# A change to a kernel

A Trainium2 kernel in raw Bass. Each change is traced through the code before it is run; then its result is given, and at the end why.

## The inputs

From the reference program:

~~~python
kernel_name = 'mk_flamingo_gated_d1_seqx_r8_9ce867'
~~~

The reference program's inputs, by name, type and shape:

~~~text
x: float32 [16, 64, 128]
ctx_1024: float32 [16, 64, 128]
mask_BxS2_bf0: bool [16, 64]
g_xattn: float32 [1]
g_ffn: float32 [1]
L0_xattn_Wq: float32 [128, 128]
L0_xattn_bq: float32 [128]
L0_xattn_Wkv: float32 [128, 256]
L0_xattn_bkv: float32 [256]
L0_xattn_Wout: float32 [128, 128]
L0_xattn_bout: float32 [128]
L0_ffn_router_w: float32 [128, 8]
L0_ffn_router_b: float32 [8]
L0_ffn_w_c_fc: float32 [8, 128, 512]
L0_ffn_b_c_fc: float32 [8, 1, 512]
L0_ffn_w_gate: float32 [8, 128, 512]
L0_ffn_b_gate: float32 [8, 1, 512]
L0_ffn_w_c_proj: float32 [8, 512, 128]
L0_ffn_b_c_proj: float32 [8, 1, 128]
~~~

## The kernel

This version passes the check below. Parts that the changes do not touch are left out, as marked.

~~~python
from contextlib import ExitStack
import concourse.bass as bass
from concourse import mybir
F32 = mybir.dt.float32
BF16 = mybir.dt.bfloat16
U8 = mybir.dt.uint8
U32 = mybir.dt.uint32
ALU = mybir.AluOpType
ACT = mybir.ActivationFunctionType
AX_X = mybir.AxisListType.X
EPS = 1e-5
MASKED = -1.0e30
LOAD_FACTOR = 1.2
TOP_K = 2
def gated_attention_moe(nc, x, ctx_in, mask, g_xattn, g_ffn, wq, bq, wkv, bkv, wout, bout,
                        router_w, router_b, w_fc, b_fc, w_gate, b_gate, w_proj, b_proj, out):
    B, T, C = x.shape
    E = router_w.shape[1]
    F = w_fc.shape[2]
    H = 16
    D = C // H
    CAP = int(LOAD_FACTOR * TOP_K * T // E)
    P = 2 * T
    NP = B // 2
    HALF = C // 2
    HH = H // 2
    FC = F // 128
    SLOTS = 2 * CAP
    PS = E * SLOTS
    ES = B * CAP
    GROUPS = [(0, 3), (3, 3), (6, 2)]
    GW = 3 * SLOTS
    SCALE = float(D) ** -0.5
    assert P == 128 and C == 128 and D == 8 and NP == 8 and E == 8
    with ExitStack() as stack:
        def sb(name, shape, dt=F32):
            return stack.enter_context(nc.sbuf_tensor(name, shape, dt))
        def ps(name, shape):
            return stack.enter_context(nc.psum_tensor(name, shape, F32))
        def sem(name):
            return stack.enter_context(nc.semaphore(name))
# ... lines 42 to 60 left out
        rb_bc = sb("rb_bc", [P, E])
        mask_nat = sb("mask_nat", [P, NP, T], U8)
        mask_u8 = sb("mask_u8", [64, NP, T], U8)
        penalty = sb("penalty", [64, NP, T], BF16)
        batch_row = sb("batch_row", [64, P], BF16)
# ... lines 66 to 78 left out
        before = sb("before", [P, P], BF16)
# ... lines 80 to 93 left out
        qbd = sb("qbd", [P, 2, NP, 2, T])
# ... lines 95 to 108 left out
        lg = sb("lg", [P, NP, E])
        mx = sb("mx", [P, NP, 8])
        ix = sb("ix", [P, NP, 8], U32)
# ... lines 112 to 128 left out
        oT = kflat[:, 3 * NP * P:3 * NP * (P + GW)].rearrange("p (g n w) -> p g n w", g=3, n=NP)
        xe = vbd[:, 0:E * NP * SLOTS].rearrange("p (e n s) -> p e n s", e=E, n=NP)
        hs = sb("hs", [128, 2, ES])
        hg = sb("hg", [128, 2, ES])
        z = sb("z", [128, 3, ES])
        osl = sb("osl", [128, 2, 4, C])
        fin = c_sb
        pS = [ps(f"pS{r}", [128, 1024]) for r in range(2)]
        pT2 = ps("pT2", [128, 1024])
        p6 = ps("p6", [128, 512])
        p7 = ps("p7", [128, 512])
        OS_PS = [pT2[:, 512:1024]] * 5 + [pS[0][:, 0:512]]
        LATE = 5
        BANKS = [pS[0][:, 0:512], pS[0][:, 512:1024], pS[1][:, 0:512], pS[1][:, 512:1024]]
        X2T_PS = [p6[:, 2 * P:3 * P]] * LATE + [BANKS[p % 2][:, 0:P] for p in range(LATE, NP)]
        LG_PS = [p7[:, C:C + E]] * LATE + [BANKS[2][:, k * E:(k + 1) * E] for k in range(NP - LATE)]
        O_PS = [p6[:, 0:2 * P]] * (NP - 1) + [BANKS[3][:, 0:2 * P]]
        Y_PS = [p7[:, 0:C]] * (NP - 1) + [BANKS[2][:, 0:C]]
        IDLE = pT2[:, 512:1024]
        COUNT_PS = [pT2[:, 0:512], BANKS[0]]
        XE_PS = [pT2[:, 0:512], BANKS[3], p6[:, :], p7[:, :], BANKS[1], BANKS[2], BANKS[0], BANKS[3]]
        ld_x = [sem(f"ld_x{h}") for h in range(2)]
        ld_ctx = [sem(f"ld_ctx{h}") for h in range(2)]
        ld_wq = sem("ld_wq")
        ld_wkv = sem("ld_wkv")
        ld_bias = sem("ld_bias")
        ld_gate = sem("ld_gate")
        ld_mask = sem("ld_mask")
        ld_wout = sem("ld_wout")
        ld_router = sem("ld_router")
        bT_ps = sem("bT_ps")
        bT_ready = sem("bT_ready")
        ld_exp = [sem(f"ld_exp{e}") for e in range(E)]
        st_out = sem("st_out")
        pool_chain = sem("pool_chain")
        dve_chain = sem("dve_chain")
        c_ident = sem("c_ident")
        c_head = sem("c_head")
# ... lines 167 to 190 left out
        s_ps = sem("s_ps")
        shifted = sem("shifted")
# ... lines 193 to 197 left out
        lg_read = sem("lg_read")
# ... lines 199 to 202 left out
        pT_ps = sem("pT_ps")
# ... lines 204 to 207 left out
        x2_ready = sem("x2_ready")
        xb_ready = sem("xb_ready")
        tg_ready = sem("tg_ready")
        xn2_ready = sem("xn2_ready")
        rstd2_late = sem("rstd2_late")
        xn2_late = sem("xn2_late")
        x2T_ps = sem("x2T_ps")
        x2T_ready = sem("x2T_ready")
        lg_ps = sem("lg_ps")
# ... lines 217 to 239 left out
        XH = NP // 2
        ks_v = ks[:, :].rearrange("p (f g x) -> p f g x", f=2, g=2)
        kbd_v = kbd[:, :, :].rearrange("p h (f g x) -> p h f g x", f=2, g=2)
        def row(v):
            return v.rearrange("(o c) -> o c", o=1)
        def link(eng, chain, count, ins):
            count[0] += 1
            ins.then_inc(chain, 1)
            eng.wait_ge(chain, count[0])
        block = stack.enter_context(nc.Block())
        @block.sync
        def _(sp):
# ... lines 252 to 267 left out
            sp.dma_start(wout_sb[:, :], wout).then_inc(ld_wout, 16)
            sp.dma_start(bout_bc[:, :], row(bout).broadcast_to([P, C])).then_inc(ld_gate, 16)
            sp.dma_start(gx[:, :], row(g_xattn).broadcast_to([P, 1])).then_inc(ld_gate, 16)
            sp.dma_start(gf[:, :], row(g_ffn).broadcast_to([P, 1])).then_inc(ld_gate, 16)
            sp.dma_start(rw_sb[:, :], router_w).then_inc(ld_router, 16)
            sp.dma_start(rb_bc[:, :], row(router_b).broadcast_to([P, E])).then_inc(ld_router, 16)
            for e in range(E):
                sp.dma_start(wfc_sb[:, e, :], w_fc[e]).then_inc(ld_exp[e], 16)
# ... lines 276 to 282 left out
        def _(pool):
            n = [0]
            g = nc.gpsimd
            def then(ins):
                link(pool, pool_chain, n, ins)
            then(g.memset(ident[:, :], 0.0))
# ... lines 289 to 297 left out
            g.memset(mhalf[:, :], -0.5).then_inc(c_head, 1)
            g.memset(vbd[:, 0:B * HH * 16], 0.0).then_inc(c_zero, 1)
            for h in range(2):
                lo, hi = h * XH, (h + 1) * XH
                pool.wait_ge(var_ready, h + 1)
                then(g.tensor_scalar(veps[:, lo:hi], mv[:, lo:hi, 1], EPS, None, ALU.add))
                g.tensor_tensor(rstd[:, lo:hi], veps[:, lo:hi], mhalf[:, lo:hi], ALU.pow).then_inc(rstd_ready, 1)
            g.memset(vbd[:, B * HH * 16:], 0.0).then_inc(c_zero, 1)
            then(g.memset(batch_row[:, :], 0.0))
            g.memset(batch_row[0:1, 0:T], 1.0).then_inc(c_pair, 1)
            pool.wait_ge(c_pair, 1)
            g.memset(batch_row[32:33, T:P], 1.0).then_inc(c_pair, 1)
            pool.wait_ge(c_pair, 2)
            then(g.memset(ones_q[:, :, :], 0.0))
# ... lines 312 to 322 left out
            then(g.memset(before[:, :], 1.0))
            then(g.affine_select(out=before[:, :], in_=before[:, :], compare_op=ALU.is_gt, fill=0.0,
                                 base=0, pattern=[[1, P]], channel_multiplier=-1))
            g.memset(before[0:T, T:P], 0.0).then_inc(c_route, 1)
            pool.wait_ge(c_route, 1)
            then(g.memset(same[:, :], 1.0))
            g.memset(same[0:T, T:P], 0.0).then_inc(c_route, 1)
            pool.wait_ge(c_route, 2)
            g.memset(same[T:P, 0:T], 0.0).then_inc(c_route, 1)
            pool.wait_ge(c_route, 3)
            g.iota(iota_e[:, :], [[1, E]], base=0, channel_multiplier=0,
                   allow_small_or_imprecise_dtypes=True).then_inc(c_route, 1)
            g.iota(iota_s[:, :], [[1, CAP]], base=1, channel_multiplier=0,
                   allow_small_or_imprecise_dtypes=True).then_inc(c_route, 1)
            pool.wait_ge(bias_y_ready, 1)
            pool.wait_ge(tg_ready, 1)
            then(g.tensor_scalar(tb[:, :], bias_y[:, :], tgx[:, 0:1], None, ALU.mult))
            g.tensor_tensor(xb[:, :, :], xt[:, :, :], tb[:, :].unsqueeze(1).broadcast_to([P, NP, C]),
                            ALU.add).then_inc(xb_ready, 1)
            g.memset(disp[:, :, :], 0.0).then_inc(disp_zero, 1)
            g.memset(coll[:, :, :], 0.0).then_inc(disp_zero, 1)
            for p in range(NP):
                pool.wait_ge(x2_stats, p + 1)
                then(g.tensor_scalar(veps2[:, p:p + 1], mv2[:, p, 1:2], EPS, None, ALU.add))
                power = g.tensor_tensor(rstd2[:, p:p + 1], veps2[:, p:p + 1], mhalf[:, p:p + 1], ALU.pow)
                if p < LATE:
                    then(power)
                    g.tensor_scalar(xn2[:, p, :], x2[:, p, :], mv2[:, p, 0:1], rstd2[:, p:p + 1],
                                    ALU.subtract, ALU.mult).then_inc(xn2_ready, 1)
                else:
                    power.then_inc(rstd2_late, 1)
            for a in range(2):
                pool.wait_ge(slot_ready, a + 1)
                q = slice(64 * a, 64 * a + 64)
                cv = coll[q, :, :].rearrange("p n (e a s) -> p (n e) a s", a=2, s=CAP)[:, :, a, :]
                pv = pw[q, :, :].rearrange("p n e -> p (n e)").unsqueeze(2).broadcast_to([T, NP * E, CAP])
                g.tensor_tensor(cv, cv, pv, ALU.mult).then_inc(coll_ready, 1)
                pool.wait_ge(coll_ready, a + 1)
        @block.tensor
        def _(pe):
            mm = nc.tensor.matmul
            def keep_busy(bank, times):
                for _ in range(times):
                    mm(bank[:, 0:128], ident[:, :], ident[:, :], start=True, stop=True)
            pe.wait_ge(c_ident, 1)
            keep_busy(BANKS[1], 7)
            for h in range(2):
                pe.wait_ge(ld_ctx[h], 16)
                for j in range(XH):
                    last = nc.tensor.transpose(pT2[:, 512 * h + 128 * j:512 * h + 128 * j + 128],
                                               c_sb[:, h * XH + j, :], ident[:, :])
                last.then_inc(cT_ps, 1)
                keep_busy(BANKS[1], 2)
            pe.wait_ge(cT_ready, 2)
            pe.wait_ge(ld_wkv, 16)
            cTv = cT[:, :].rearrange("c (n a j) -> c a n j", a=2, j=T)
            for f in range(2):
                for a in range(2):
                    last = mm(BANKS[2 + f][64 * a:64 * a + 64, :], wkv_sb[:, HALF * f:HALF * f + HALF],
                              cTv[:, a], start=True, stop=True, tile_position=(0, 64 * a))
                last.then_inc(k_ps, 1)
            pe.wait_ge(ld_bias, 16 * 6)
            nc.tensor.transpose(BANKS[0][:, 0:77], b_rows[:, :], ident[0:77, 0:77]).then_inc(bT_ps, 1)
            for h in range(2):
                pe.wait_ge(xn_ready, h + 1)
                for j in range(XH):
                    last = nc.tensor.transpose(pT2[:, 512 * h + 128 * j:512 * h + 128 * j + 128],
                                               xn[:, h * XH + j, :], ident[:, :])
                last.then_inc(xT_ps, 1)
            keep_busy(BANKS[1], 2)
            pe.wait_ge(xT_ready, 2)
            pe.wait_ge(ld_wq, 16)
            xTv = xnT[:, :].rearrange("c (n a j) -> c a n j", a=2, j=T)
            for f in range(2):
                for a in range(2):
                    last = mm((p6, p7)[f][64 * a:64 * a + 64, :], wq_sb[:, HALF * f:HALF * f + HALF],
                              xTv[:, a], start=True, stop=True, tile_position=(0, 64 * a))
                last.then_inc(q_ps, 1)
            kv = kbd[:, :, :].rearrange("p h (f n j) -> p f n h j", f=2, n=NP)
            def scores(p):
                if p >= 2:
                    pe.wait_ge(shifted, p - 1)
                if p == NP // 2:
                    pe.wait_ge(qbd_ready_dve, 4)
                    pe.wait_ge(qbd_ready_act, 4)
                    pe.wait_ge(kbd_ready_act, 7)
                    pe.wait_ge(kbd_ready_pool, 4)
                for f in range(2):
                    bank = pS[p % 2][:, 512 * f:512 * f + 512]
                    mm(bank, batch_row[:, :], penalty[:, p, :].unsqueeze(1).broadcast_to([64, HH, T]),
                       start=True, stop=False)
                    last = mm(bank, qbd[:, f, p, :, :].rearrange("p a i -> p (a i)"), kv[:, f, p],
                              start=False, stop=True)
                last.then_inc(s_ps, 1)
            def transpose_probs(p):
                pe.wait_ge(exped, p + 1)
                for h in range(2):
                    if p == 0:
                        pe.wait_ge(v_ready, 8)
                    else:
                        pe.wait_ge(pT_ready, 2 * (p - 1) + h + 1)
                    for m in range(4 * h, 4 * h + 4):
                        last = nc.tensor.transpose(
                            pT2[:, 128 * m:128 * m + 128],
                            pm[:, p % 2, 2 * m:2 * m + 2, :].rearrange("p h j -> p (h j)"), ident[:, :])
                    last.then_inc(pT_ps, 1)
            def weighted_values(p):
                pe.wait_ge(pT_ready, 2 * (p + 1))
# ... lines 431 to 436 left out
                for a in range(2):
                    for q in range(2):
                        for r in range(4):
                            at = (2 * p + a) * 256 + 64 * r + 32 * q
                            m = 2 * r + q
                            last = mm(O_PS[p][32 * r:32 * r + 32, a * T:(a + 1) * T], vbd[:, at:at + 32],
                                      pT[:, p % 2, m * 128 + a * T:m * 128 + (a + 1) * T],
                                      start=(q == 0), stop=(q == 1), tile_position=(0, 32 * r))
                for q in range(2):
                    for r in range(4):
                        m = 2 * r + q
                        last = mm(O_PS[p][32 * r:32 * r + 32, P:2 * P], ones_q[:, q, :],
                                  pT[:, p % 2, m * 128:m * 128 + 128],
                                  start=(q == 0), stop=(q == 1), tile_position=(0, 32 * r))
                last.then_inc(o_ps, 1)
            def turn_x2(p):
                if p < LATE:
                    pe.wait_ge(aT_ready, p + 3)
                    pe.wait_ge(xn2_ready, p + 1)
                else:
                    if p >= LATE + 2:
                        pe.wait_ge(x2T_ready, p - 1)
                    pe.wait_ge(xn2_late, p + 1 - LATE)
                nc.tensor.transpose(X2T_PS[p], xn2[:, p, :], ident[:, :]).then_inc(x2T_ps, 1)
            def logits(p):
                pe.wait_ge(x2T_ready, p + 1)
                if p < LATE:
                    pe.wait_ge(x2_ready, p + 3)
                else:
                    pe.wait_ge(x2_ready, NP)
                if 1 <= p < LATE:
                    pe.wait_ge(lg_read, p)
                mm(LG_PS[p], xn2T[:, p, :], rw_sb[:, :], start=True, stop=True).then_inc(lg_ps, 1)
            def project(p):
                pe.wait_ge(aT_ready, p + 1)
                if 1 <= p < NP - 1:
                    pe.wait_ge(x2_ready, p)
                if 3 <= p < NP - 1:
                    pe.wait_ge(lg_read, p - 2)
                mm(Y_PS[p], aT[:, p % 2, :], wout_sb[:, :], start=True, stop=True).then_inc(y_ps, 1)
            def values(t):
                for b in range(8 * t, 8 * t + 8):
                    for s in range(2):
                        last = mm(pT2[64 * s:64 * s + 64, b * 64:b * 64 + 64],
                                  cT[:, b * T:(b + 1) * T], wv[:, s], start=True, stop=True,
                                  tile_position=(0, 64 * s))
                last.then_inc(v_ps, 1)
            wv = wkv_sb[:, C:2 * C].rearrange("c (m s d) -> c s m d", s=2, d=D)
            values(0)
            pe.wait_ge(c_pair, 2)
            pe.wait_ge(pen_ready, 2)
            pe.wait_ge(bT_ready, 1)
            pe.wait_ge(qbd_ready_dve, 2)
            pe.wait_ge(qbd_ready_act, 2)
            pe.wait_ge(kbd_ready_act, 3)
            pe.wait_ge(kbd_ready_dve, 5)
            scores(0)
            values(1)
            scores(1)
            pe.wait_ge(qbd_ready_act, 4)
            pe.wait_ge(bvm_ready, 1)
            pe.wait_ge(ld_wout, 16)
            mm(p7[:, 0:C], bvm[:, :], wout_sb[:, :], start=True, stop=True).then_inc(bvy_ps, 1)
            pe.wait_ge(c_quarter, 4)
            pe.wait_ge(ld_router, 32)
            for p in range(NP + 1):
                if p >= 6:
                    logits(p - 6)
                if p >= NP - 1:
                    keep_busy(BANKS[1], 2)
                if 1 <= p < NP - 1:
                    scores(p + 1)
                if p >= 1:
                    transpose_probs(p - 1)
                if p >= 3:
                    if p == 3:
                        pe.wait_ge(bias_y_ready, 1)
                    project(p - 3)
                if p >= 5:
                    turn_x2(p - 5)
                if p == NP:
                    keep_busy(BANKS[1], 2)
                if p >= 2:
                    weighted_values(p - 2)
            logits(3)
            weighted_values(NP - 1)
            keep_busy(IDLE, 2)
            project(NP - 2)
            turn_x2(4)
            keep_busy(IDLE, 2)
            project(NP - 1)
            logits(4)
            def counts(g):
                pe.wait_ge(oh_ready, 2 * g + 2)
                pe.wait_ge(c_route, 5)
                first, second = (oh[:, k, g * XH:(g + 1) * XH, :].rearrange("p n e -> p (n e)") for k in range(2))
                w = XH * E
                mm(COUNT_PS[g][:, 0:w], before[:, :], first, start=True, stop=True)
                mm(COUNT_PS[g][:, w:2 * w], before[:, :], second, start=True, stop=False)
                mm(COUNT_PS[g][:, w:2 * w], same[:, :], first, start=False, stop=True).then_inc(pos_ps, 1)
            def dispatch(n):
                pe.wait_ge(disp_ready, (2, 2, 2, 2, 4, 4, 6, 6)[n])
                if n == NP - 1:
                    pe.wait_ge(xe_ready_act, 2)
                mm(XE_PS[n][:, 0:PS], xn2[:, n, :], disp[:, n, :], start=True, stop=True).then_inc(xe_ps, 1)
            turn_x2(5)
            keep_busy(IDLE, 2)
            turn_x2(6)
            counts(0)
            keep_busy(IDLE, 2)
            turn_x2(7)
            keep_busy(IDLE, 2)
            for p in range(LATE, NP):
                logits(p)
            for n in range(XH):
                dispatch(n)
            keep_busy(IDLE, 2)
            counts(1)
            keep_busy(IDLE, 2)
            for n in range(XH, NP):
                dispatch(n)
            keep_busy(IDLE, 3)
            def up(m):
                e, c = divmod(m, FC)
                if m < 2:
                    pe.wait_ge(xe_ready_act, 6)
                    pe.wait_ge(xe_ready_dve, 2)
                else:
                    pe.wait_ge(u_ready, m - 1)
                if c == 0:
                    pe.wait_ge(ld_exp[e], 48)
                rhs = xe[:, e, :, :].rearrange("c n s -> c (n s)")
                mm(pS[m % 2][:, 0:ES], wfc_sb[:, e, 128 * c:128 * c + 128], rhs, start=True, stop=True)
                mm(pS[m % 2][:, 512:512 + ES], wg_sb[:, e, 128 * c:128 * c + 128], rhs,
                   start=True, stop=True).then_inc(hg_ps, 1)
            def down(m):
                e, c = divmod(m, FC)
                pe.wait_ge(z_ready, m + 1)
                if c == 0 and e >= 1:
                    pe.wait_ge(oT_ready, e)
                last = mm(pT2[:, 0:ES], wp_sb[:, e, c, :], z[:, m % 3, :], start=(c == 0), stop=(c == FC - 1))
                if c == FC - 1:
                    last.then_inc(f_ps, 1)
            def turn_coll(i):
                gr, h = divmod(i, 2)
                e0, ne = GROUPS[gr]
                w = ne * SLOTS
                if i >= 1:
                    pe.wait_ge(collT_ready, i)
                for j in range(4):
                    last = nc.tensor.transpose(pT2[0:w, 512 + 128 * j:512 + 128 * j + 128],
                                               coll[:, 4 * h + j, e0 * SLOTS:e0 * SLOTS + w], ident[:, :])
                last.then_inc(cT2_ps, 1)
            def turn_out(i):
                gr, h = divmod(i, 2)
                e0, ne = GROUPS[gr]
                w = ne * SLOTS
                pe.wait_ge(collT_ready, 6)
                if 1 <= i < 5:
                    pe.wait_ge(os_ready, i)
                pe.wait_ge(oT_ready, e0 + ne)
                for j in range(4):
                    last = nc.tensor.transpose(OS_PS[i][0:w, 128 * j:128 * j + 128],
                                               oT[:, gr, 4 * h + j, 0:w], ident[:, :])
                last.then_inc(os_ps, 1)
            def collect(i):
                gr, h = divmod(i, 2)
                w = GROUPS[gr][1] * SLOTS
                pe.wait_ge(os_ready, i + 1)
                for j in range(4):
                    last = mm((p6, p7)[h][:, 128 * j:128 * j + 128], collT[0:w, gr, 4 * h + j, :],
                              osl[0:w, i % 2, j, :], start=(gr == 0 and j == 0), stop=(gr == 2),
                              skip_group_check=True)
                last.then_inc(yf_ps, 1)
            M = E * FC
            extra = {10: lambda: (pe.wait_ge(coll_ready, 2), turn_coll(0)), 11: lambda: turn_coll(1),
# ... lines 613 to 629 left out
        def _(act):
# ... lines 631 to 641 left out
            act.wait_ge(bT_ps, 1)
            sc.activation(bT[:, :], BANKS[0][:, 0:77], ACT.Copy).then_inc(bT_ready, 1)
            act.wait_ge(bT_ready, 1)
            act.wait_ge(k_ps, 1)
            sc.activation(ks[:, 0:512], BANKS[2], ACT.Identity, bias=bk_sb[:, 0:1]).then_inc(k_ready, 1)
            act.wait_ge(xT_ps, 2)
            sc.activation(xnT[:, 512:1024], pT2[:, 512:1024], ACT.Copy).then_inc(xT_ready, 1)
# ... lines 649 to 672 left out
            def later_keys(h):
                sc.activation(kbd_v[:, h, :, 1, :], ks_v[:, :, 1, :], ACT.Copy, scale=hmask[:, h:h + 1]
                              ).then_inc(kbd_ready_act, 1)
# ... lines 676 to 678 left out
            def exps(p):
                act.wait_ge(shifted, p + 1)
                sc.activation(pm[:, p % 2, :, :], pm[:, p % 2, :, :], ACT.Exp).then_inc(exped, 1)
            def x2T_out(p):
                act.wait_ge(x2T_ps, p + 1)
                sc.activation(xn2T[:, p, :], X2T_PS[p], ACT.Copy).then_inc(x2T_ready, 1)
            def probs_out(p):
                if p >= 2:
                    act.wait_ge(o_ps, p - 1)
                for h in range(2):
                    act.wait_ge(pT_ps, 2 * p + h + 1)
                    sc.activation(pT[:, p % 2, 512 * h:512 * h + 512], pT2[:, 512 * h:512 * h + 512],
                                  ACT.Copy).then_inc(pT_ready, 1)
# ... lines 692 to 701 left out
            def slots_in(n):
                act.wait_ge(xe_ps, n + 1)
                sc.activation(xe[:, :, n, :], XE_PS[n][:, 0:PS].rearrange("c (e s) -> c e s", e=E),
                              ACT.Copy).then_inc(xe_ready_act, 1)
# ... lines 706 to 713 left out
            def hidden(m):
                e, c = divmod(m, FC)
                act.wait_ge(hg_ps, m + 1)
                if m >= 2:
                    act.wait_ge(u_ready, m - 1)
                sc.activation(hs[:, m % 2, :], pS[m % 2][:, 0:ES], ACT.Identity,
                              bias=bfc_sb[:, e, c:c + 1]).then_inc(h_ready, 1)
            def silu(m):
                act.wait_ge(u_ready, m + 1)
                sc.activation(z[:, m % 3, :], hg[:, m % 2, :], ACT.Silu).then_inc(z_ready, 1)
            def expert_out(e):
                gr = min(e // 3, 2)
                k = e - GROUPS[gr][0]
                act.wait_ge(f_ps, e + 1)
                sc.activation(oT[:, gr, :, k * SLOTS:(k + 1) * SLOTS],
                              pT2[:, 0:ES].rearrange("c (n s) -> c n s", n=NP), ACT.Identity,
                              bias=bp_sb[:, e:e + 1]).then_inc(oT_ready, 1)
            M = E * FC
# ... lines 732 to 739 left out
        def _(dve):
            v = nc.vector
            n = [0]
            def then(ins):
                link(dve, dve_chain, n, ins)
            def norm_stats(src, st, m_v, k):
                then(v.bn_stats(st[:, k, :], src[:, k, :]))
                return v.bn_aggr(m_v[:, k, :], st[:, k, :])
            v.memset(penalty[:, :, :], 0.0).then_inc(dve_chain, 1)
            n[0] += 1
            v.memset(qbd[:, :, :, :, :], 0.0).then_inc(qbd_zero, 1)
            for h in range(2):
                dve.wait_ge(ld_x[h], 16)
                for k in range(h * XH, (h + 1) * XH):
                    v.bn_stats(stats[:, k, :], x_sb[:, k, :]).then_inc(dve_chain, 1)
                n[0] += XH
                dve.wait_ge(dve_chain, n[0])
                for k in range(h * XH, (h + 1) * XH):
                    last = v.bn_aggr(mv[:, k, :], stats[:, k, :])
                    if k < (h + 1) * XH - 1:
                        last.then_inc(dve_chain, 1)
                        n[0] += 1
                last.then_inc(var_ready, 1)
            for h in range(2):
                dve.wait_ge(rstd_ready, h + 1)
                for k in range(h * XH, (h + 1) * XH):
                    last = v.tensor_scalar(xn[:, k, :], x_sb[:, k, :], mv[:, k, 0:1], rstd[:, k:k + 1],
                                           ALU.subtract, ALU.mult)
                last.then_inc(xn_ready, 1)
            dve.wait_ge(bT_ready, 1)
            v.tensor_scalar(bqs[:, :], bq_sb, SCALE, None, ALU.mult).then_inc(bqs_ready, 1)
            dve.wait_ge(k_ps, 2)
            v.tensor_scalar(ks[:, 512:1024], BANKS[3], bk_sb[:, 1:2], None, ALU.add).then_inc(k_ready, 1)
            dve.wait_ge(xT_ps, 1)
            v.tensor_copy(xnT[:, 0:512], pT2[:, 0:512]).then_inc(xT_ready, 1)
# ... lines 775 to 785 left out
            for h in range(2):
                for a in range(2):
                    q = slice(64 * a, 64 * a + 64)
                    v.tensor_scalar(qbd[q, 0, h * XH:h * XH + XH, a, :],
                                    p6[q, 256 * h:256 * h + 256].rearrange("p (n i) -> p n i", n=XH),
                                    bq_sb[q, 0:1], SCALE, ALU.add, ALU.mult).then_inc(qbd_ready_dve, 1)
            v.tensor_copy(bvm[:, :], bv_sb.broadcast_to([C, P])).then_inc(bvm_ready, 1)
            then(v.tensor_reduce(nmask[:, :], mask_nat[:, :, :], AX_X, ALU.add))
            then(v.tensor_scalar(live[:, :], nmask[:, :], -1.0, float(T), ALU.mult, ALU.add))
            then(v.reciprocal(rlive[:, :], live[:, :]))
            then(v.tensor_tensor(nmask[:, :], live[:, :], rlive[:, :], ALU.mult))
            v.tensor_tensor(nanfix[:, :], nmask[:, :], nmask[:, :], ALU.subtract).then_inc(nan_ready, 1)
            def shift(p):
                dve.wait_ge(s_ps, p + 1)
                sv = pS[p % 2][:, :].rearrange("p (h j) -> p h j", h=H)
                then(v.tensor_reduce(negmax[:, p, :], sv, AX_X, ALU.max, negate=True))
                if p >= 2:
                    dve.wait_ge(pT_ps, 2 * (p - 1))
                v.tensor_tensor(pm[:, p % 2, :, :], sv, negmax[:, p, :].unsqueeze(2).broadcast_to([P, H, T]),
                                ALU.add).then_inc(shifted, 1)
            def attention_out(p):
                dve.wait_ge(o_ps, p + 1)
                then(v.reciprocal(rden[:, p % 2, :], O_PS[p][:, P:2 * P]))
                if p >= 2:
                    dve.wait_ge(y_ps, p - 1)
                v.tensor_tensor(aT[:, p % 2, :], O_PS[p][:, 0:P], rden[:, p % 2, :], ALU.mult).then_inc(aT_ready, 1)
            def normalise_late(p):
                dve.wait_ge(rstd2_late, p + 1 - LATE)
                v.tensor_scalar(xn2[:, p, :], x2[:, p, :], mv2[:, p, 0:1], rstd2[:, p:p + 1],
                                ALU.subtract, ALU.mult).then_inc(xn2_late, 1)
            def best(p):
                if p == 0:
                    dve.wait_ge(ld_router, 32)
                dve.wait_ge(lg_ps, p + 1)
                v.tensor_tensor(lg[:, p, :], LG_PS[p], rb_bc[:, :], ALU.add).then_inc(lg_read, 1)
                dve.wait_ge(lg_read, p + 1)
                then(v.max(mx[:, p, :], lg[:, p, :]))
                v.max_index(ix[:, p, :], mx[:, p, :], lg[:, p, :]).then_inc(dve_chain, 1)
                n[0] += 1
            def residual(p):
                if p == 0:
                    dve.wait_ge(xb_ready, 1)
                    dve.wait_ge(tg_ready, 2)
                dve.wait_ge(y_ps, p + 1)
                v.scalar_tensor_tensor(out=x2[:, p, :], in0=Y_PS[p], scalar=tgx[:, 0:1], in1=xb[:, p, :],
                                       op0=ALU.mult, op1=ALU.add).then_inc(x2_ready, 1)
                dve.wait_ge(x2_ready, p + 1)
                norm_stats(x2, stats2, mv2, p).then_inc(x2_stats, 1)
            for p in range(NP + 1):
                if p >= 6:
                    best(p - 6)
                if p < NP:
                    shift(p)
                if p == 1:
                    dve.wait_ge(bvy_ps, 1)
                    dve.wait_ge(ld_gate, 48)
                    v.tensor_tensor(bias_y[:, :], p7[:, 0:C], bout_bc[:, :], ALU.add).then_inc(bias_y_ready, 1)
                if p >= 3:
                    residual(p - 3)
                if p >= 2:
                    attention_out(p - 2)
            def best_late():
                pairs = slice(LATE, NP)
                dve.wait_ge(lg_ps, NP)
                v.tensor_tensor(lg[:, pairs, :], BANKS[2][:, 0:(NP - LATE) * E].rearrange("p (n e) -> p n e", e=E),
                                rb_bc[:, :].unsqueeze(1).broadcast_to([P, NP - LATE, E]), ALU.add
                                ).then_inc(lg_read, 1)
                dve.wait_ge(lg_read, LATE + 1)
                for p in range(LATE, NP):
                    v.max(mx[:, p, :], lg[:, p, :]).then_inc(dve_chain, 1)
                n[0] += NP - LATE
                dve.wait_ge(dve_chain, n[0])
                for p in range(LATE, NP):
                    v.max_index(ix[:, p, :], mx[:, p, :], lg[:, p, :]).then_inc(dve_chain, 1)
                n[0] += NP - LATE
            def choices(g):
                pairs = slice(g * XH, (g + 1) * XH)
                dve.wait_ge(dve_chain, n[0])
                dve.wait_ge(c_route, 5)
                then(v.tensor_copy(idf[:, :, pairs].rearrange("p k n -> p n k"), ix[:, pairs, 0:2]))
                for k in range(2):
                    v.tensor_tensor(oh[:, k, pairs, :], iota_e[:, :].unsqueeze(1).broadcast_to([P, XH, E]),
                                    idf[:, k, pairs].unsqueeze(2).broadcast_to([P, XH, E]), ALU.is_equal
                                    ).then_inc(oh_ready, 1)
            def places(g):
                pairs = slice(g * XH, (g + 1) * XH)
                w = XH * E
                dve.wait_ge(pos_ps, g + 1)
                dve.wait_ge(oh_ready, 2 * g + 2)
                for k, pos in ((0, pos0), (1, pos1)):
                    v.scalar_tensor_tensor(out=pos[:, pairs, :].rearrange("p n e -> p (n e)"),
                                           in0=COUNT_PS[g][:, k * w:(k + 1) * w], scalar=1.0,
                                           in1=oh[:, k, pairs, :].rearrange("p n e -> p (n e)"),
                                           op0=ALU.add, op1=ALU.mult).then_inc(dve_chain, 1)
                n[0] += 2
                dve.wait_ge(dve_chain, n[0])
                then(v.tensor_tensor(slot[:, pairs, :], pos0[:, pairs, :], pos1[:, pairs, :], ALU.add))
            def dispatching(lo, hi, a):
                q = slice(64 * a, 64 * a + 64)
                dvw = disp[q, lo:hi, :].rearrange("p n (e a s) -> p (n e) a s", a=2, s=CAP)
                v.tensor_tensor(dvw[:, :, a, :],
                                slot[q, lo:hi, :].rearrange("p n e -> p (n e)").unsqueeze(2)
                                .broadcast_to([T, (hi - lo) * E, CAP]),
                                iota_s[q, :].unsqueeze(1).broadcast_to([T, (hi - lo) * E, CAP]), ALU.is_equal
                                ).then_inc(disp_ready, 1)
            best(3)
            attention_out(NP - 1)
            residual(NP - 2)
            choices(0)
            residual(NP - 1)
            normalise_late(5)
            normalise_late(6)
            places(0)
            best(4)
            dve.wait_ge(disp_zero, 2)
            dispatching(0, XH, 0)
            normalise_late(7)
            dispatching(0, XH, 1)
            best_late()
            choices(1)
            v.tensor_tensor(dl[:, :], mx[:, :, 1], mx[:, :, 0], ALU.subtract).then_inc(dl_ready, 1)
            places(1)
            for lo in (XH, XH + 2):
                for a in range(2):
                    dispatching(lo, lo + 2, a)
            for i in (5, 7):
                dve.wait_ge(xe_ps, i + 1)
                v.tensor_copy(xe[:, :, i, :], XE_PS[i][:, 0:PS].rearrange("c (e s) -> c e s", e=E)
                              ).then_inc(xe_ready_dve, 1)
            def gate(m):
                e, c = divmod(m, FC)
                dve.wait_ge(h_ready, m + 1)
                if m >= 2:
                    dve.wait_ge(z_ready, m - 1)
                v.scalar_tensor_tensor(out=hg[:, m % 2, :], in0=pS[m % 2][:, 512:512 + ES],
                                       scalar=bg_sb[:, e, c:c + 1], in1=hs[:, m % 2, :],
                                       op0=ALU.add, op1=ALU.mult).then_inc(u_ready, 1)
            def coll_out(i):
                gr, h = divmod(i, 2)
                w = GROUPS[gr][1] * SLOTS
                dve.wait_ge(cT2_ps, i + 1)
                v.tensor_copy(collT[0:w, gr, 4 * h:4 * h + 4, :].rearrange("s n t -> s (n t)"),
                              pT2[0:w, 512:1024]).then_inc(collT_ready, 1)
            def slots_out(i):
                gr, h = divmod(i, 2)
                w = GROUPS[gr][1] * SLOTS
                dve.wait_ge(os_ps, i + 1)
                if i >= 2:
                    dve.wait_ge(yf_ps, i - 1)
                v.tensor_copy(osl[0:w, i % 2, :, :].rearrange("s n c -> s (n c)"),
                              OS_PS[i][0:w, :]).then_inc(os_ready, 1)
            def weights():
# ... lines 938 to 941 left out
                for k, w in ((0, pw0), (1, pw1)):
                    v.tensor_tensor(w[:, :, :], oh[:, k, :, :],
                                    pr[:, k, :].unsqueeze(2).broadcast_to([P, NP, E]), ALU.mult
                                    ).then_inc(dve_chain, 1)
                v.tensor_scalar(slotc[:, :, :], slot[:, :, :], float(CAP), None, ALU.min).then_inc(dve_chain, 1)
                n[0] += 3
                dve.wait_ge(dve_chain, n[0])
                then(v.tensor_tensor(pw[:, :, :], pw0[:, :, :], pw1[:, :, :], ALU.add))
            def reads_of(a):
                q = slice(64 * a, 64 * a + 64)
                cv = coll[q, :, :].rearrange("p n (e a s) -> p (n e) a s", a=2, s=CAP)[:, :, a, :]
                v.tensor_tensor(cv, slotc[q, :, :].rearrange("p n e -> p (n e)").unsqueeze(2)
                                .broadcast_to([T, NP * E, CAP]),
                                iota_s[q, :].unsqueeze(1).broadcast_to([T, NP * E, CAP]), ALU.is_equal
                                ).then_inc(slot_ready, 1)
            M = E * FC
# ... lines 958 to 970 left out
            for h in range(2):
                dve.wait_ge(yf_ps, 5 + h)
                v.scalar_tensor_tensor(out=fin[:, 4 * h:4 * h + 4, :].rearrange("p n c -> p (n c)"),
                                       in0=(p6, p7)[h][:, :], scalar=tgf[:, 0:1],
                                       in1=x2[:, 4 * h:4 * h + 4, :].rearrange("p n c -> p (n c)"),
                                       op0=ALU.mult, op1=ALU.add).then_inc(fin_ready, 1)
_INS = ["x", "ctx_1024", "mask_BxS2_bf0", "g_xattn", "g_ffn", "L0_xattn_Wq", "L0_xattn_bq", "L0_xattn_Wkv",
        "L0_xattn_bkv", "L0_xattn_Wout", "L0_xattn_bout", "L0_ffn_router_w", "L0_ffn_router_b",
        "L0_ffn_w_c_fc", "L0_ffn_b_c_fc", "L0_ffn_w_gate", "L0_ffn_b_gate", "L0_ffn_w_c_proj",
        "L0_ffn_b_c_proj"]
_OUTS = [((16, 64, 128), "float32")]
def kernel(**inputs):
# ... lines 983 to 988 left out
    for name in _INS:
        a = _np.ascontiguousarray(inputs[name])
        arrays[f"in_{name}_dram"] = a
        args.append(nc.dram_tensor(f"in_{name}_dram", a.shape, _mybir.dt.from_np(a.dtype), kind="ExternalInput").ap())
    for i, (shape, dtype) in enumerate(_OUTS):
        dt = _mybir.dt.from_np(_np.dtype(dtype))
        args.append(nc.dram_tensor(f"out_{i}_dram", shape, dt, kind="ExternalOutput").ap())
# ... lines 996 to 1000 left out
~~~

## The check

Each version is built for the chip and then run in the instruction-level simulator with its race detector on. The run must end, and the outputs must be finite and agree with the reference within bounds. A version can fail by a data race, a semaphore race, a deadlock, NaN or inf, wrong values, a read of memory that it has not written, or a refusal by the build. The simulator fills memory that was never written with NaN and refuses most reads of bytes that still belong to an earlier tile.

## Change 1, to the kernel above

~~~diff
--- before.py
+++ after.py
@@ -138,10 +138,12 @@
         p6 = ps("p6", [128, 512])
         p7 = ps("p7", [128, 512])
         OS_PS = [pT2[:, 512:1024]] * 5 + [pS[0][:, 0:512]]
-        LATE = 5
+        LATE = 4
+        DVE_NORM = 5
         BANKS = [pS[0][:, 0:512], pS[0][:, 512:1024], pS[1][:, 0:512], pS[1][:, 512:1024]]
         X2T_PS = [p6[:, 2 * P:3 * P]] * LATE + [BANKS[p % 2][:, 0:P] for p in range(LATE, NP)]
-        LG_PS = [p7[:, C:C + E]] * LATE + [BANKS[2][:, k * E:(k + 1) * E] for k in range(NP - LATE)]
+        LG_PS = [(p7[:, C + p * E:C + (p + 1) * E] if p < LATE else BANKS[2][:, (p - LATE) * E:(p - LATE + 1) * E])
+                 for p in range(NP)]
         O_PS = [p6[:, 0:2 * P]] * (NP - 1) + [BANKS[3][:, 0:2 * P]]
         Y_PS = [p7[:, 0:C]] * (NP - 1) + [BANKS[2][:, 0:C]]
         IDLE = pT2[:, 512:1024]
@@ -345,7 +347,7 @@
                 pool.wait_ge(x2_stats, p + 1)
                 then(g.tensor_scalar(veps2[:, p:p + 1], mv2[:, p, 1:2], EPS, None, ALU.add))
                 power = g.tensor_tensor(rstd2[:, p:p + 1], veps2[:, p:p + 1], mhalf[:, p:p + 1], ALU.pow)
-                if p < LATE:
+                if p < DVE_NORM:
                     then(power)
                     g.tensor_scalar(xn2[:, p, :], x2[:, p, :], mv2[:, p, 0:1], rstd2[:, p:p + 1],
                                     ALU.subtract, ALU.mult).then_inc(xn2_ready, 1)
@@ -399,21 +401,21 @@
                               xTv[:, a], start=True, stop=True, tile_position=(0, 64 * a))
                 last.then_inc(q_ps, 1)
             kv = kbd[:, :, :].rearrange("p h (f n j) -> p f n h j", f=2, n=NP)
-            def scores(p):
-                if p >= 2:
+            def scores(p, f):
+                if p >= 2 and f == 0:
                     pe.wait_ge(shifted, p - 1)
-                if p == NP // 2:
+                if p == NP // 2 and f == 0:
                     pe.wait_ge(qbd_ready_dve, 4)
                     pe.wait_ge(qbd_ready_act, 4)
                     pe.wait_ge(kbd_ready_act, 7)
                     pe.wait_ge(kbd_ready_pool, 4)
-                for f in range(2):
-                    bank = pS[p % 2][:, 512 * f:512 * f + 512]
-                    mm(bank, batch_row[:, :], penalty[:, p, :].unsqueeze(1).broadcast_to([64, HH, T]),
-                       start=True, stop=False)
-                    last = mm(bank, qbd[:, f, p, :, :].rearrange("p a i -> p (a i)"), kv[:, f, p],
-                              start=False, stop=True)
-                last.then_inc(s_ps, 1)
+                bank = pS[p % 2][:, 512 * f:512 * f + 512]
+                mm(bank, batch_row[:, :], penalty[:, p, :].unsqueeze(1).broadcast_to([64, HH, T]),
+                   start=True, stop=False)
+                last = mm(bank, qbd[:, f, p, :, :].rearrange("p a i -> p (a i)"), kv[:, f, p],
+                          start=False, stop=True)
+                if f == 1:
+                    last.then_inc(s_ps, 1)
             def transpose_probs(p):
                 pe.wait_ge(exped, p + 1)
                 for h in range(2):
@@ -456,23 +458,21 @@
                 else:
                     if p >= LATE + 2:
                         pe.wait_ge(x2T_ready, p - 1)
-                    pe.wait_ge(xn2_late, p + 1 - LATE)
+                    if p < DVE_NORM:
+                        pe.wait_ge(xn2_ready, p + 1)
+                    else:
+                        pe.wait_ge(xn2_late, p + 1 - DVE_NORM)
                 nc.tensor.transpose(X2T_PS[p], xn2[:, p, :], ident[:, :]).then_inc(x2T_ps, 1)
             def logits(p):
                 pe.wait_ge(x2T_ready, p + 1)
-                if p < LATE:
-                    pe.wait_ge(x2_ready, p + 3)
-                else:
-                    pe.wait_ge(x2_ready, NP)
-                if 1 <= p < LATE:
-                    pe.wait_ge(lg_read, p)
+                pe.wait_ge(x2_ready, p + 3 if p < LATE else NP)
                 mm(LG_PS[p], xn2T[:, p, :], rw_sb[:, :], start=True, stop=True).then_inc(lg_ps, 1)
             def project(p):
                 pe.wait_ge(aT_ready, p + 1)
                 if 1 <= p < NP - 1:
                     pe.wait_ge(x2_ready, p)
-                if 3 <= p < NP - 1:
-                    pe.wait_ge(lg_read, p - 2)
+                if p == NP - 2:
+                    pe.wait_ge(lg_read, 1)
                 mm(Y_PS[p], aT[:, p % 2, :], wout_sb[:, :], start=True, stop=True).then_inc(y_ps, 1)
             def values(t):
                 for b in range(8 * t, 8 * t + 8):
@@ -490,9 +490,11 @@
             pe.wait_ge(qbd_ready_act, 2)
             pe.wait_ge(kbd_ready_act, 3)
             pe.wait_ge(kbd_ready_dve, 5)
-            scores(0)
+            scores(0, 0)
+            scores(0, 1)
             values(1)
-            scores(1)
+            scores(1, 0)
+            scores(1, 1)
             pe.wait_ge(qbd_ready_act, 4)
             pe.wait_ge(bvm_ready, 1)
             pe.wait_ge(ld_wout, 16)
@@ -500,14 +502,17 @@
             pe.wait_ge(c_quarter, 4)
             pe.wait_ge(ld_router, 32)
             for p in range(NP + 1):
+                if p >= NP - 1:
+                    pe.wait_ge(shifted, NP - 1)
+                    keep_busy(BANKS[1], 2)
+                if 1 <= p < NP - 1:
+                    scores(p + 1, 0)
+                if p >= 1:
+                    transpose_probs(p - 1)
+                if 1 <= p < NP - 1:
+                    scores(p + 1, 1)
                 if p >= 6:
                     logits(p - 6)
-                if p >= NP - 1:
-                    keep_busy(BANKS[1], 2)
-                if 1 <= p < NP - 1:
-                    scores(p + 1)
-                if p >= 1:
-                    transpose_probs(p - 1)
                 if p >= 3:
                     if p == 3:
                         pe.wait_ge(bias_y_ready, 1)
@@ -525,7 +530,6 @@
             turn_x2(4)
             keep_busy(IDLE, 2)
             project(NP - 1)
-            logits(4)
             def counts(g):
                 pe.wait_ge(oh_ready, 2 * g + 2)
                 pe.wait_ge(c_route, 5)
@@ -540,22 +544,22 @@
                     pe.wait_ge(xe_ready_act, 2)
                 mm(XE_PS[n][:, 0:PS], xn2[:, n, :], disp[:, n, :], start=True, stop=True).then_inc(xe_ps, 1)
             turn_x2(5)
-            keep_busy(IDLE, 2)
+            counts(0)
+            keep_busy(IDLE, 4)
             turn_x2(6)
-            counts(0)
             keep_busy(IDLE, 2)
             turn_x2(7)
             keep_busy(IDLE, 2)
             for p in range(LATE, NP):
                 logits(p)
-            for n in range(XH):
+            for n in range(XH - 1):
                 dispatch(n)
-            keep_busy(IDLE, 2)
             counts(1)
-            keep_busy(IDLE, 2)
+            dispatch(XH - 1)
+            keep_busy(IDLE, 1)
             for n in range(XH, NP):
                 dispatch(n)
-            keep_busy(IDLE, 3)
+            keep_busy(IDLE, 1)
             def up(m):
                 e, c = divmod(m, FC)
                 if m < 2:
@@ -810,18 +814,25 @@
                     dve.wait_ge(y_ps, p - 1)
                 v.tensor_tensor(aT[:, p % 2, :], O_PS[p][:, 0:P], rden[:, p % 2, :], ALU.mult).then_inc(aT_ready, 1)
             def normalise_late(p):
-                dve.wait_ge(rstd2_late, p + 1 - LATE)
+                dve.wait_ge(rstd2_late, p + 1 - DVE_NORM)
                 v.tensor_scalar(xn2[:, p, :], x2[:, p, :], mv2[:, p, 0:1], rstd2[:, p:p + 1],
                                 ALU.subtract, ALU.mult).then_inc(xn2_late, 1)
-            def best(p):
-                if p == 0:
-                    dve.wait_ge(ld_router, 32)
-                dve.wait_ge(lg_ps, p + 1)
-                v.tensor_tensor(lg[:, p, :], LG_PS[p], rb_bc[:, :], ALU.add).then_inc(lg_read, 1)
-                dve.wait_ge(lg_read, p + 1)
-                then(v.max(mx[:, p, :], lg[:, p, :]))
-                v.max_index(ix[:, p, :], mx[:, p, :], lg[:, p, :]).then_inc(dve_chain, 1)
-                n[0] += 1
+            def best(g):
+                pairs = range(g * XH, (g + 1) * XH)
+                both = slice(g * XH, (g + 1) * XH)
+                dve.wait_ge(ld_router, 32)
+                dve.wait_ge(lg_ps, (g + 1) * XH)
+                src = p7[:, C:C + XH * E] if g == 0 else BANKS[2][:, 0:XH * E]
+                v.tensor_tensor(lg[:, both, :], src.rearrange("p (n e) -> p n e", e=E),
+                                rb_bc[:, :].unsqueeze(1).broadcast_to([P, XH, E]), ALU.add).then_inc(lg_read, 1)
+                dve.wait_ge(lg_read, g + 1)
+                for p in pairs:
+                    v.max(mx[:, p, :], lg[:, p, :]).then_inc(dve_chain, 1)
+                n[0] += XH
+                dve.wait_ge(dve_chain, n[0])
+                for p in pairs:
+                    v.max_index(ix[:, p, :], mx[:, p, :], lg[:, p, :]).then_inc(dve_chain, 1)
+                n[0] += XH
             def residual(p):
                 if p == 0:
                     dve.wait_ge(xb_ready, 1)
@@ -832,8 +843,6 @@
                 dve.wait_ge(x2_ready, p + 1)
                 norm_stats(x2, stats2, mv2, p).then_inc(x2_stats, 1)
             for p in range(NP + 1):
-                if p >= 6:
-                    best(p - 6)
                 if p < NP:
                     shift(p)
                 if p == 1:
@@ -842,22 +851,10 @@
                     v.tensor_tensor(bias_y[:, :], p7[:, 0:C], bout_bc[:, :], ALU.add).then_inc(bias_y_ready, 1)
                 if p >= 3:
                     residual(p - 3)
+                if p == NP:
+                    normalise_late(DVE_NORM)
                 if p >= 2:
                     attention_out(p - 2)
-            def best_late():
-                pairs = slice(LATE, NP)
-                dve.wait_ge(lg_ps, NP)
-                v.tensor_tensor(lg[:, pairs, :], BANKS[2][:, 0:(NP - LATE) * E].rearrange("p (n e) -> p n e", e=E),
-                                rb_bc[:, :].unsqueeze(1).broadcast_to([P, NP - LATE, E]), ALU.add
-                                ).then_inc(lg_read, 1)
-                dve.wait_ge(lg_read, LATE + 1)
-                for p in range(LATE, NP):
-                    v.max(mx[:, p, :], lg[:, p, :]).then_inc(dve_chain, 1)
-                n[0] += NP - LATE
-                dve.wait_ge(dve_chain, n[0])
-                for p in range(LATE, NP):
-                    v.max_index(ix[:, p, :], mx[:, p, :], lg[:, p, :]).then_inc(dve_chain, 1)
-                n[0] += NP - LATE
             def choices(g):
                 pairs = slice(g * XH, (g + 1) * XH)
                 dve.wait_ge(dve_chain, n[0])
@@ -888,20 +885,18 @@
                                 .broadcast_to([T, (hi - lo) * E, CAP]),
                                 iota_s[q, :].unsqueeze(1).broadcast_to([T, (hi - lo) * E, CAP]), ALU.is_equal
                                 ).then_inc(disp_ready, 1)
-            best(3)
+            best(0)
             attention_out(NP - 1)
             residual(NP - 2)
             choices(0)
             residual(NP - 1)
-            normalise_late(5)
             normalise_late(6)
             places(0)
-            best(4)
+            normalise_late(7)
             dve.wait_ge(disp_zero, 2)
             dispatching(0, XH, 0)
-            normalise_late(7)
             dispatching(0, XH, 1)
-            best_late()
+            best(1)
             choices(1)
             v.tensor_tensor(dl[:, :], mx[:, :, 1], mx[:, :, 0], ALU.subtract).then_inc(dl_ready, 1)
             places(1)
~~~

### Trace

1. Hunks in diff order.
- Constants: LATE 5 to 4, new DVE_NORM = 5. X2T_PS[4] moves from p6 to BANKS[0], so 5, 6 and 7 sit in BANKS[1], [0], [1]. LG_PS gets p7 columns 128+8p for p<4 and BANKS[2] columns 8(p-4) after.
- Pool: the split between `xn2_ready` and `rstd2_late` now uses DVE_NORM.
- PE `scores(p, f)`: one half per call, `s_ps` on f=1.
- `turn_x2`, `logits`, `project`: waits rewritten. The per-pair `lg_read` waits go, and `project(6)` waits `lg_read` 1.
- PE loop: keep_busy first behind `shifted` 7, the scores halves around `transpose_probs`, logits later.
- PE tail: `logits(4)` removed from its early place, counts(0) before turn_x2(6), counts(1) before dispatch(3), keep_busy counts changed.
- DVE: `best(g)` handles four pairs; `best_late` removed; normalise_late(5) moves into the loop; tail reordered.

2. Does keep_busy(BANKS[1]) hit a read of pS[0]? At p=7 and 8 the PE waits `shifted` 7, which is shift(6), the last reader of pS[0]. Shift(7) reads pS[1]. Shift(6) needs `s_ps` 7 (scores(6,1) at p=5) and `pT_ps` 10 (transpose_probs(4), p=5). All of these are issued before p=7, so the wait is reachable. At p=8 the same value already holds.

3. Can the scores split deadlock or disturb a group? At p=1: scores(2,0) waits `shifted` 1, then transpose_probs(0), then scores(2,1). Transpose_probs(0) needs `exped` 1, hence shift(0), hence `s_ps` 1 from before the loop. At p=4: scores(5,0) waits `shifted` 4; transpose_probs(3) needs `exped` 4 and `pT_ready` 5 and 6, resting on earlier scores and transposes and on weighted_values(0). DVE shift(5) needs `pT_ps` 8, which is transpose_probs(3), so it already depended on that transpose. At p=6: scores(7,0), transpose_probs(5), scores(7,1) give `s_ps` 8. Each half opens and closes its group inside one bank, and the transposes go to pT2, so no start flag clears an open group. The once-only waits on f==0 precede both halves at p=4. Closed.

4. p7 traffic. Loop p=6: logits(0) waits `x2_ready` 3, so residual(2) has read Y. project(3) waits `x2_ready` 3. Loop p=7: logits(1) waits 4, after residual(3); then project(4). Loop p=8: logits(2) waits 5; project(5). Then logits(3) waits 6, so residual(5) is past. No PE write to p7 meets a DVE read of Y.
Are the earlier logits lost when project uses start=True? The Trainium skill's PSUM page says `first_mm` clears bits over the bank, not data. Columns 128:160 stay, disjoint from Y's 0:128, and none accumulates.
The read is `src = p7[:, C:C + XH * E]`, after `lg_ps` 4. The next p7 writer is project(6), behind `pe.wait_ge(lg_read, 1)`. Closed.

5. Does that new wait loop? best(0) stands after the DVE loop. That loop ends with residual(5) (`y_ps` 6, project(5) at PE p=8), normalise_late(5) and attention_out(6) (`o_ps` 7, weighted_values(6) at p=8). Pool gives `rstd2_late` 1 after `x2_stats` 6. best(0) then needs logits(3), issued before project(6). logits(3) needs turn_x2(3), issued at p=8 on `aT_ready` 6 and `xn2_ready` 4. None needs project(6). The ACT calling order is left out and unchanged; no guess at it.

6. p6. turn_x2(0) at p=5 waits `aT_ready` 3, so O of pair 2 is read. turn_x2(3) waits `aT_ready` 6, after weighted_values(5). weighted_values(6) follows in the same bank; its opening waits are partly left out. The sequence turn_x2(q-3), weighted_values(q) is the same as before for q up to 6.

7. Late transposes. turn_x2(4) writes BANKS[0], whose last reader shift(6) is closed by `shifted` 7; data by `xn2_ready` 5. turn_x2(5) writes BANKS[1], data by `xn2_late` 1. turn_x2(6) rewrites BANKS[0] after `x2T_ready` 5, which is x2T_out(4). turn_x2(7) rewrites BANKS[1] after `x2T_ready` 6. The reuse threshold LATE+2 = 6 fits.

8. Xn2 producers. Pool writes pairs 0 to 4, `xn2_ready` reaching 5. DVE writes 5, 6, 7 on `rstd2_late` 1, 2, 3 and increments `xn2_late` 1, 2, 3; PE waits p-4. mv2[5] was written by DVE and reread there, but the Pool answer follows `x2_stats` 6, so completion is ordered by semaphore.

9. Tail cycle by hand. DVE: attention_out(7), residual(6) on `y_ps` 7, choices(0) gives `oh_ready` 2, residual(7) on `y_ps` 8. PE: project(6), turn_x2(4), project(7), turn_x2(5), counts(0). Counts(0) needs `oh_ready` 2, reachable because project(6) comes earlier. Its bank pT2[:,0:512] was last read by probs_out(7), covered by `pT_ready` 16 in weighted_values(7). DVE normalise_late(6), places(0) on `pos_ps` 1, normalise_late(7): PE turn_x2(6) and turn_x2(7) follow counts(0), no circle. IDLE writes touch the other pT2 bank only.

10. Late logits. They write BANKS[2] columns 0:32 over Y_PS[7]; `x2_ready` 8 means residual(7) has read it. best(1) waits `lg_ps` 8 and reads 32 columns. `lg_read` reaches 2, as awaited. No PE write to BANKS[2] occurs until dispatch(5), behind `disp_ready` 4, issued on DVE after best(1).

11. Counts(1) into BANKS[0]: X2T of pair 6 was read, since logits(7) waited `x2T_ready` 8. Its input needs `oh_ready` 4, from choices(1) after best(1), whose logits precede counts(1). Dispatch(0..2) need only `disp_ready` 2, issued before best(1). Banks of dispatch: pT2 low (places(0) read it first), BANKS[3] (attention_out(7)), p6 (same), p7 (best(0), residual(6)). dispatch(4) BANKS[1] after `x2T_ready` 8; dispatch(6) BANKS[0] after `disp_ready` 6, past places(1); dispatch(7) after `xe_ready_act` 2. No conflict.

12. Chain accounting in best(g): four max increments, n += 4, wait; four max_index increments, n += 4. The Trainium skill's VectorE page warns that the pipeline drain does not make a same-engine read-after-write safe; here lg is waited by `lg_read` g+1, mx by the chain. ix is waited in choices by `dve.wait_ge(dve_chain, n[0])`; dl after choices(1) sees mx complete. Router bias is waited with `ld_router` 32. Operands: one PSUM input of shape [128,4,8] and one SBUF broadcast, legal for VectorE.

13. Weighing: no step leaves an unordered pair, a cycle or a wrong index. The riskiest new access is best(0)'s bulk read of p7 beside project(6), closed by `pe.wait_ge(lg_read, 1)`. Residual doubt lies in the omitted ACT schedule and the waits in weighted_values. The forecast is a pass.

Verdict before the run: it passes the check (chance of passing: 85 in 100).

### Result

The version passed the check.

## Why change 1 passed

A near version failed with a data race:

~~~text
PsumBankConflict: PSUM bank conflict (core 0): PE WRITE(pS0) and the earlier DVE READ(pS0) both use PSUM bank 1, partitions 0-31, and nothing orders them: the earlier instruction is DVE instruction #78 and engine PE is only synchronized with DVE instructions through #76.
Prior Instruction I-1499 : DVE TensorTensor wait:S[pT_ps]>=10 out=[dt.float32@pm_set:[[2048, 128], [1, 1024]]] in=[dt.float32@pS0_set:[[1024, 128], [1, 1024]], dt.float32@negmax_set+96:[[128, 128], [1, 16], [0, 64]]] op=AluOpType.add  update:S[shifted]++1
[cut]
~~~

From that version to this one:

~~~diff
--- before.py
+++ after.py
@@ -504,4 +504,5 @@
             for p in range(NP + 1):
                 if p >= NP - 1:
+                    pe.wait_ge(shifted, NP - 1)
                     keep_busy(BANKS[1], 2)
                 if 1 <= p < NP - 1:
~~~

The tightest place is `keep_busy(BANKS[1], 2)` on PE trip 7. It writes the upper half of pS0, which shift(6) reads on DVE.

In the passing kernel, `logits(p - 6)` stood first in the trip. On trip 7, logits(1) waited `x2_ready` 4. That is residual(3), issued after shift(6) on DVE, so the read was covered. The change moves logits below keep_busy and loses that cover.

The new `pe.wait_ge(shifted, NP - 1)` restores it: `shifted` 7 is incremented by shift(6)'s own read.

The near version lacks exactly that line. Its message names a DVE TensorTensor reading pS0, with `wait:S[pT_ps]>=10` and `update:S[shifted]++1`. Since 2*(6-1) = 10, this is shift(6). The message says PE is synchronised only through #76, while the read is #78. The last earlier DVE wait on PE is likely project(3)'s or turn_x2(1)'s `aT_ready` 4, from attention_out(3), two instructions before.

The rule comes from the message and from the PSUM page: two engines may not use one bank and quadrant unordered. The wait is reachable, since scores(6,1) and transpose_probs(4) are both issued on trip 5.

On a chip. No chip run of this version is shown, and a pass in the simulator leaves that open.

The trace in hindsight. The forecast was right. Step 2 decided it: it tied keep_busy(BANKS[1]) to shift(6) and `shifted` 7. It did not say that logits(1) had given the cover before.

Step 11 is false in "p6 (same)", meaning attention_out(7): O_PS[7] is BANKS[3]. The last p6 readers before dispatch(2) are attention_out(6) and x2T_out(3).

Step 6 left weighted_values' opening waits open and steps 5 and 13 the ACT order, all on left-out lines. The pass settles these for the simulator only.

To carry over. When a block with waits moves below a PSUM write on the same engine, find which earlier reader those waits covered, and check that a wait before the write still reaches that reader's own increment or a later one.
